# A change to a kernel

A Trainium2 kernel in raw Bass. Each change is traced through the code before it is run; then its result is given, and at the end why.

## The inputs

From the reference program:

~~~python
kernel_name = 'mk_seq_postln_d1_jaxref_r8_15ba76'
_drawn_inputs = setup_inputs
def setup_inputs(seed: int=0):
    np.random.seed(seed)
    _w = jnp.asarray
    def _L0_attn_setup():
        import jax, jax.numpy as jnp
        import numpy as np
        D_MODEL = 256
        N_HEADS = 16
        SEQ_LEN = 256
        BATCH = 2
        BIAS_MAX = 8.0
        def alibi_bias(n_heads, seq_len, dtype):
            pos = jnp.arange(1 - seq_len, 1, dtype=dtype)
            m = jnp.arange(1, n_heads + 1, dtype=dtype) * (BIAS_MAX / n_heads)
            slopes = 1.0 / 2.0 ** m
            return pos[None, :] * slopes[:, None]
        key = jax.random.key(seed)
        k1, k2, k3 = jax.random.split(key, 3)
        s = 1.0 / np.sqrt(D_MODEL)
        x = jax.random.normal(k1, (BATCH, SEQ_LEN, D_MODEL), dtype=jnp.float32)
        Wqkv = jax.random.normal(k2, (3 * D_MODEL, D_MODEL), dtype=jnp.float32) * s
        b_qkv = jnp.zeros((3 * D_MODEL,), dtype=jnp.float32)
        Wout = jax.random.normal(k3, (D_MODEL, D_MODEL), dtype=jnp.float32) * s
        b_out = jnp.zeros((D_MODEL,), dtype=jnp.float32)
        return {'x': x, 'Wqkv': Wqkv, 'b_qkv': b_qkv, 'Wout': Wout, 'b_out': b_out}
    _L0_attn_in = _L0_attn_setup()
    def _L0_ffn_setup():
        import jax, jax.numpy as jnp
        import numpy as np
        TOP_K = 8
        key = jax.random.key(seed)
        k0, k1, k2, k3, k4 = jax.random.split(key, 5)
        B, S, H = (1, 128, 256)
        E, I = (64, 96)
        return {'hidden_states': jax.random.normal(k0, (B, S, H), dtype=jnp.float32), 'gate_w': jax.random.normal(k1, (E, H), dtype=jnp.float32) * 0.02, 'w1': jax.random.normal(k2, (E, H, I), dtype=jnp.float32) * 0.02, 'w3': jax.random.normal(k3, (E, H, I), dtype=jnp.float32) * 0.02, 'w2': jax.random.normal(k4, (E, I, H), dtype=jnp.float32) * 0.02}
    _L0_ffn_in = _L0_ffn_setup()
    _d = {'L0_attn_x': _L0_attn_in['x'], 'L0_attn_Wqkv': _L0_attn_in['Wqkv'], 'L0_attn_b_qkv': _L0_attn_in['b_qkv'], 'L0_attn_Wout': _L0_attn_in['Wout'], 'L0_attn_b_out': _L0_attn_in['b_out'], 'L0_ffn_gate_w': _L0_ffn_in['gate_w'], 'L0_ffn_w1': _L0_ffn_in['w1'], 'L0_ffn_w3': _L0_ffn_in['w3'], 'L0_ffn_w2': _L0_ffn_in['w2']}
    _x0 = _d['L0_attn_x']
    _d['L0_attn_x'] = jax.random.normal(jax.random.fold_in(jax.random.key(seed), 1), (2, 512, 256), dtype=_x0.dtype)
    del _x0
    return _d
def setup_inputs(seed=0):
    import zlib
    import numpy as np
    out = dict(_drawn_inputs(seed))
    spreads = {'L0_attn_b_qkv': (0.0, 0.1), 'L0_attn_b_out': (0.0, 0.1)}
    factors = {'L0_ffn_gate_w': 8.0, 'L0_ffn_w1': 8.0, 'L0_ffn_w3': 8.0, 'L0_ffn_w2': 8.0}
    for name, (base, spread) in spreads.items():
        noise = np.random.default_rng([zlib.crc32(name.encode()), seed]).standard_normal(out[name].shape)
        drawn = base * np.exp(spread * noise) if base else spread * noise
        out[name] = jnp.asarray(drawn.astype(out[name].dtype))
    for name, factor in factors.items():
        out[name] = (out[name] * factor).astype(out[name].dtype)
    return out
~~~

## The kernel

This version passes the check below. Parts that the changes do not touch are left out, as marked.

~~~python
from contextlib import ExitStack
import numpy as np
import concourse.bass as bass
from concourse import mybir
F32 = mybir.dt.float32
BF16 = mybir.dt.bfloat16
F16 = mybir.dt.float16
I32 = mybir.dt.int32
U32 = mybir.dt.uint32
ALU = mybir.AluOpType
ACT = mybir.ActivationFunctionType
AX = mybir.AxisListType
P = 128
NEG = -1.0e30
# ... lines 15 to 20 stand in the diff
    slopes = (np.float32(1.0) / np.float32(2.0) ** m).astype(np.float32)
    bias = slopes[:, None] * pos[None, :]
# ... lines 23 to 28 left out
def layer(nc, x, w_qkv, b_qkv, w_out, b_out, gate_w, w1, w3, w2, out):
    B, S, D = x.shape
    H, HD = 16, D // 16
    E, _, I = w1.shape
    TOPK = 8
    T = B * S // P
    TB = S // P
    KC = D // P
    G = 4
    UNITS = B * H // G
    NT = E + (B * S * TOPK - E) // P + 1
    ROUNDS = NT + GR
    EPS = 1e-5
    x_tiles = x.rearrange("b (t p) d -> p (b t) d", p=P)
    out_tiles = out.rearrange("b (t p) d -> (b t) p d", p=P)
    with ExitStack() as ctx:
        def sem(name):
            return ctx.enter_context(nc.semaphore(name))
        def dram(name, shape, dt):
            return nc.dram_tensor(name, shape, dt, kind="Internal").ap()
# ... lines 49 to 51 left out
        x1_d = dram("x1_d", (B * S, D), F32)
        y_d = dram("y_d", (NT * P, D), F32)
        def sb(name, shape, dt, c=ctx):
            return c.enter_context(nc.sbuf_tensor(name, shape, dt))
        w13 = sb("w13", [P, E, 2, KC, I], F32)
        X = sb("X", [P, T, D], F32)
        ident = sb("ident", [P, P], F32)
        identb = sb("identb", [P, P], BF16)
        stats = sb("stats", [P, T, 6], F32)
# ... lines 61 to 66 stand in the diff
        VH = HD + 1
        V = sb("V", [P, T, H * VH + 16], F32, att)
        WoT = sb("WoT", [P, 4, D], F32, att)
# ... lines 70 to 75 stand in the diff
        xT = sb("xT", [P, KC, B * S], F32, pro)
        qk_f = sb("qk_f", [P, 2, S], F32, pro)
        qk_r = sb("qk_r", [P, 2, S], F32, pro)
# ... lines 79 to 85 stand in the diff
        pro.close()
        PT = sb("PT", [P, PRING, 2, S], F32, att)
# ... lines 88 to 127 stand in the diff
        silu = sb("silu", [P, 2, I], F32)
        act_a = sb("act_a", [P, 2, I], F32)
        aT = sb("aT", [I, 2, P], F32)
        yo = sb("yo", [P, 4, D], F32)
        ps = ctx.enter_context(nc.psum_tensor("ps", [P, 8, 512], F32))
        x_in = [sem(f"x_in{b}") for b in range(B)]
        wqkv_in = sem("wqkv_in"); bias_in = sem("bias_in"); wo_in = sem("wo_in"); rows_in = sem("rows_in")
        consts = sem("consts"); pads = sem("pads")
        pe_job = sem("pe_job"); act_job = sem("act_job"); dve_job = sem("dve_job")
        part1 = sem("part1"); rest1 = sem("rest1"); part2 = sem("part2"); part3 = sem("part3")
        pieces_out = [sem(f"pieces_out{i}") for i in range(2)]
        stack_in = [sem(f"stack_in{i}") for i in range(4)]
# ... lines 140 to 151 stand in the diff
        a_ready = sem("a_ready"); aT_ps = sem("aT_ps"); aT_ready = sem("aT_ready"); y_ps = sem("y_ps")
        yo_ready = sem("yo_ready"); y_out = [sem(f"y_out{i}") for i in range(4)]
        row_in = [sem(f"row_in{i}") for i in range(8)]
        wk_ready = sem("wk_ready"); rows_used = sem("rows_used"); fin_ready = sem("fin_ready"); out_done = sem("out_done")
        dve_step = sem("dve_step"); pool_step = sem("pool_step")
        jobs = [("wT", 0), ("wT", 1), ("wT", 2)]
# ... lines 158 to 161 left out
        qk_jobs = [j for j in jobs if j[0] == "qk"]
        def evacuated(eng, i):
# ... lines 164 to 203 stand in the diff
        def _(sp):
            sp.dma_start(w_raw[:, :, :], w_qkv.rearrange("(r p) d -> p r d", p=P)).then_inc(wqkv_in, 16)
# ... lines 206 to 223 left out
            def read_stack(u):
                b, g = divmod(u, 4)
                for r in (4 * b + 2 * (g // 2), 4 * b + 2 * (g // 2) + 1):
                    sp.wait_ge(pieces_out[r % 2], 48 * (r // 2 + 1))
                if u >= 4:
                    sp.wait_ge(b_done, (u - 3) * 8)
                h0 = G * (g % 2)
                for dst, m in ((Qs, g // 2), (Ks, 2 + g // 2)):
                    sp.dma_start(dst[0:96, g, :, :],
                                 stack_d[b, m, h0 * HD:(h0 + G) * HD, :, :].rearrange("(h d) j t -> (d j) h t", d=HD)
                                 ).then_inc(stack_in[g], 16)
            def load_w13(n):
                e = slice(4 * n, 4 * n + 4)
                for j, w in enumerate((w1, w3)):
                    sp.dma_start(w13[:, e, j, :, :].rearrange("p e c i -> p e (c i)"),
                                 w[e].rearrange("e (p c) i -> p e (c i)", c=KC)).then_inc(w13_in, 16)
            for r in range(len(qk_jobs)):
                write_pieces(r)
# ... lines 242 to 256 stand in the diff
                    sp.dma_start(y_d[t * P:(t + 1) * P, :], yo[:, t % 4, :]).then_inc(y_out[t % 4], 16)
            for t in range(T):
# ... lines 259 to 262 left out
        def _(pool):
            n = 0
            def step(ins):
                nonlocal n
                n += 1
                ins.then_inc(pool_step, 1)
                pool.wait_ge(pool_step, n)
# ... lines 270 to 287 left out
            for r in range(len(qk_jobs)):
                pool.wait_ge(part2, r + 1)
                if r >= 2:
# ... lines 291 to 325 stand in the diff
                if i >= NG:
                    pool.wait_ge(t_ps, i + 1 - NG)
# ... lines 328 to 339 left out
        def _(act):
# ... lines 341 to 353 left out
            for i, j in enumerate(jobs):
                if j[0] in on_act:
                    job(i)
                elif j[0] == "qk":
# ... lines 358 to 362 left out
                    act.copy(qk_p[:, r % 2, 1, :], qk_r[:, r % 2, :]).then_inc(part2, 1)
                    r += 1
# ... lines 365 to 372 stand in the diff
                if n >= PRING:
# ... lines 374 to 376 left out
            def heads_out(u):
                act.wait_ge(pv_done, 8 * (u + 1))
# ... lines 379 to 405 stand in the diff
            act.copy(te_row[:, 0:NT], ps[0:1, 6, 0:NT]).then_inc(te_out, 1)
            act.wait_ge(oh_used, T * TOPK)
            act.copy(ids[:, 0:NT], ps[:, 7, 0:NT]).then_inc(ids_ready, 1)
            def round_(i):
# ... lines 410 to 413 left out
                if i >= 4:
# ... lines 415 to 418 left out
                    act.copy(yo[:, t % 4, :], ps[:, 6 + t % 2, 0:D]).then_inc(yo_ready, 1)
# ... lines 420 to 428 stand in the diff
            n_step = 0
            def step(ins):
                nonlocal n_step
                n_step += 1
                ins.then_inc(dve_step, 1)
                dve.wait_ge(dve_step, n_step)
# ... lines 435 to 442 left out
            for i, j in enumerate(jobs):
# ... lines 444 to 460 left out
                elif j[0] == "v":
                    for t in (2 * j[1], 2 * j[1] + 1):
                        if t == 0:
                            dve.wait_ge(consts, 5)
                        ins = dve.tensor_tensor(V[:, t, 0:H * VH].rearrange("p (h d) -> p h d", d=VH)[:, :, 0:HD],
# ... lines 466 to 482 stand in the diff
                step(dve.tensor_scalar(m3[:, :, 0, :], m, -1.0, None, ALU.mult))
                step(dve.scalar_tensor_tensor(out=rr, in0=m, scalar=-1.0, in1=m3[:, :, 0, :], op0=ALU.mult, op1=ALU.subtract))
                step(dve.tensor_copy(m3[:, :, 1, :], rr))
                dve.tensor_tensor(m3[:, :, 2, :], rr, m3[:, :, 1, :], ALU.subtract).then_inc(mx3_ready, 1)
            def normalise(u):
                b, g = divmod(u, 4)
                dve.wait_ge(rows_ps, u + 1)
                dve.tensor_tensor(ctxT[:, b, g, :], OT[:, :], ps[:, 7, :], ALU.mult).then_inc(ctx_ready, 1)
# ... lines 491 to 501 stand in the diff
            for q in pieces_out:
# ... lines 503 to 552 stand in the diff
            step(dve.tensor_tensor_scan(cnt[:, 1, :], onesf[:, :], cnt[:, 0, :], 0.0, ALU.mult, ALU.add))
            step(dve.tensor_tensor(cnt[:, 2, :], cnt[:, 1, :], cnt[:, 0, :], ALU.subtract))
            step(dve.tensor_scalar(cnt[:, 3, :], cnt[:, 2, :], float(P), 1.0, ALU.mult, ALU.add))
# ... lines 556 to 562 stand in the diff
                ins = dve.max(sl8[:, t, :], Sl[:, t, :])
            step(ins)
            step(dve.tensor_scalar(slot_i[:, :, :], sl8[:, :, :], -1.0, None, ALU.add))
# ... lines 566 to 579 stand in the diff
            step(dve.tensor_reduce(zs[:, 1, :], Wc[:, :, :], AX.X, ALU.add))
# ... lines 581 to 583 left out
            for t in range(T):
                ins = dve.tensor_scalar(Wc[:, t, :], Wc[:, t, :], zs[:, 3, t:t + 1], None, ALU.mult)
            step(ins)
            def round_(i):
# ... lines 588 to 595 left out
                if i >= 1:
                    t = i - 1
# ... lines 598 to 612 stand in the diff
                    n = t * TOPK + k
# ... lines 614 to 616 left out
                    dve.scalar_tensor_tensor(out=X[:, t, :], in0=rows[:, n % 8, :], scalar=wk[:, t, k:k + 1], in1=X[:, t, :],
                                             op0=ALU.mult, op1=ALU.add).then_inc(rows_used, 1)
                dve.wait_ge(rows_used, (t + 1) * TOPK)
# ... lines 620 to 626 stand in the diff
        @block.tensor
        def _(pe):
            pe.wait_ge(consts, 1)
            pe.wait_ge(wqkv_in, 16)
            for i, j in enumerate(jobs):
                kind, bank = j[0], ps[:, i % 8, :]
# ... lines 633 to 661 left out
                else:
                    for c in range(KC):
                        last = pe.transpose(bank[:, c * E:(c + 1) * E], gate_raw[:, c * P:(c + 1) * P], ident[0:E, 0:E])
                last.then_inc(pe_job, 1)
            for i in range(len(jobs) - 8, len(jobs)):
# ... lines 667 to 700 stand in the diff
                    pe.wait_ge(ot_ready, u)
                for hp in range(2):
                    n = u * 8 + 2 * kb + hp
                    pe.wait_ge(exp_done, n + 1)
                    for j in range(2):
                        h = 2 * hp + j
                        last = pe.matmul(ps[32 * h:32 * h + 32, 6, kb * P:S],
                                         V[:, b * TB + kb, (G * g + h) * VH:(G * g + h) * VH + 32],
                                         PT[:, n % PRING, j, 0:S - kb * P], start=(kb == 0), stop=(kb == TB - 1))
                    last.then_inc(pv_done, 1)
            def max_rows(u):
                pe.wait_ge(mx3_ready, u + 1)
                misc_free(pe, "T", u)
                for i in range(TB):
                    last = pe.matmul(ps[0:3 * G, 7, i * P:(i + 1) * P],
                                     mx3[:, u % 2, i, :, :].rearrange("p j h -> p (j h)"), identb[:, :], start=True, stop=True)
                last.then_inc(mT_ps, 1)
            def sums(u):
                pe.wait_ge(ot_ready, u + 1)
                misc_free(pe, "S", u)
                for i in range(TB):
# ... lines 722 to 794 stand in the diff
            e = {}
# ... lines 796 to 829 left out
def kernel(**inputs):
# ... lines 831 to 836 left out
    for name in _INS:
        a = _np.ascontiguousarray(inputs[name])
        arrays[f"in_{name}_dram"] = a
        args.append(nc.dram_tensor(f"in_{name}_dram", a.shape, _mybir.dt.from_np(a.dtype), kind="ExternalInput").ap())
# ... lines 841 to 847 left out
~~~

## The check

Each version is built for the chip and then run in the instruction-level simulator with its race detector on. The run must end, and the outputs must be finite and agree with the reference within bounds. A version can fail by a data race, a semaphore race, a deadlock, NaN or inf, wrong values, a read of memory that it has not written, or a refusal by the build. The simulator fills memory that was never written with NaN and refuses most reads of bytes that still belong to an earlier tile. The race detector takes semaphore waits and drains, with what follows from them, as order. Queue order serves between TensorE's matmuls and transposes, except in the row-tile case below; on another engine it does not order a compute instruction's write after an earlier compute instruction's read, whatever the distance. It also counts as data races, when nothing orders them, two engines on one PSUM bank and 32-partition quadrant, reads included; two matmuls from different row tiles of one tiling mode into one bank and quadrant; and two Pool instructions in which different Q7 cores both read or both write the same 16 partitions, the cores being counted from each operand's start partition. A wait on an engine's compute instruction covers its earlier compute instructions. Most reads of SBUF or PSUM bytes last written under another tensor's name are refused, padding included.

## Change 1, to the kernel above

~~~diff
--- before.py
+++ after.py
@@ -15,6 +15,7 @@
 SLOTS = 3
 GR = 4
 PRING = 4
+OR = 8
 def alibi_rows(heads, seq):
     pos = np.arange(1 - seq, 1, dtype=np.float32)
     m = np.arange(1, heads + 1, dtype=np.float32) * np.float32(8.0 / heads)
@@ -61,6 +62,18 @@
         mv = sb("mv", [P, T, 2], F32)
         rstd = sb("rstd", [P, T], F32)
         gateT = sb("gateT", [P, KC, E], F32)
+        x1T = sb("x1T", [P, 4, KC, P], F32)
+        L = sb("L", [P, T, E], F32)
+        Sl = sb("Sl", [P, T, E], F32)
+        top8 = sb("top8", [P, T, 8], F32)
+        upper = sb("upper", [P, P], BF16)
+        onesb = sb("onesb", [P, P], BF16)
+        onesf = sb("onesf", [P, E], F32)
+        iota_h = sb("iota_h", [P, P], F16)
+        tok_i = sb("tok_i", [P, T], I32)
+        tok = sb("tok", [P, T], F32)
+        te_row = sb("te_row", [1, ROUNDS], I32)
+        ids = sb("ids", [P, ROUNDS], U32)
         att = ExitStack()
         Qs = sb("Qs", [102, 4, G, S], BF16, att)
         Ks = sb("Ks", [102, 4, G, S], BF16, att)
@@ -70,6 +83,7 @@
         maskA = sb("maskA", [P, P], BF16, att)
         maskB = sb("maskB", [P, P], BF16, att)
         sumsel = sb("sumsel", [P, G], F32, att)
+        bo = sb("bo", [P, D], F32, att)
         pro = ExitStack()
         w_raw = sb("w_raw", [P, 6, D], F32, pro)
         WT = sb("WT", [P, KC, 3 * D], F32, pro)
@@ -79,7 +93,6 @@
         qk_p = sb("qk_p", [P, 2, 3, S], BF16, pro)
         bqk = sb("bqk", [P, 4], F32, pro)
         bv = sb("bv", [P, D], F32, pro)
-        bo = sb("bo", [P, D], F32, pro)
         wo_raw = sb("wo_raw", [P, KC, D], F32, pro)
         wo_pad = sb("wo_pad", [P, KC, H * 32], F32, pro)
         gate_raw = sb("gate_raw", [E, D], F32, pro)
@@ -88,40 +101,27 @@
         ctxT = sb("ctxT", [P, B, 4, S], F32, att)
         OT = sb("OT", [P, S], F32, att)
         rsum = sb("rsum", [P, TB, G], F32, att)
-        rsum32 = sb("rsum32", [P, TB, G, 32], F32, att)
         mx = sb("mx", [P, 2, TB, G], F32, att)
         mr = sb("mr", [P, 2, TB, G], F32, att)
         mx3 = sb("mx3", [P, 2, TB, 3, G], BF16, att)
         mT = sb("mT", [3 * G, 2, S], BF16, att)
         att.close()
         w2s = sb("w2s", [I, E, D], F32)
-        x1T = sb("x1T", [P, 2, KC, P], F32)
-        L = sb("L", [P, T, E], F32)
         Wc = sb("Wc", [P, T, E], F32)
-        Sl = sb("Sl", [P, T, E], F32)
         Mk = sb("Mk", [P, T, E], BF16)
-        top8 = sb("top8", [P, T, 8], F32)
         sl8 = sb("sl8", [P, T, 8], F32)
         slot_u = sb("slot_u", [P, T, 8], U32)
         slot_i = sb("slot_i", [P, T, 8], I32)
         part_i = sb("part_i", [P, 2, T, 8], I32)
         part_f = sb("part_f", [P, 2, T, 8], F32)
-        upper = sb("upper", [P, P], BF16)
-        onesb = sb("onesb", [P, P], BF16)
-        onesf = sb("onesf", [P, E], F32)
-        iota_f = sb("iota_f", [P, P], F32)
-        iota_h = sb("iota_h", [P, P], F16)
-        tok = sb("tok", [P, T], F32)
         cnt = sb("cnt", [P, 4, E], F32)
         cnt_i = sb("cnt_i", [P, 2, E], I32)
         te = sb("te", [P, E + 1], F32)
-        te_row = sb("te_row", [1, ROUNDS], I32)
-        ids = sb("ids", [P, ROUNDS], U32)
         zs = sb("zs", [P, 4, T], F32)
         wk = sb("wk", [P, T, 8], F32)
-        junk = sb("junk", [P, E], F32)
-        ohA = sb("ohA", [P, 4, P], F16)
-        ohB = sb("ohB", [P, 4, P], F16)
+        junk = sb("junk", [P, 4, E], F32)
+        ohA = sb("ohA", [P, OR, P], F16)
+        ohB = sb("ohB", [P, OR, P], F16)
         NG = 4
         gx = sb("gx", [P, NG, D], F32)
         gxT = sb("gxT", [P, 2, KC, P], F32)
@@ -140,12 +140,12 @@
         a_done = sem("a_done"); max_done = sem("max_done"); mx3_ready = sem("mx3_ready"); mT_ps = sem("mT_ps")
         mT_ready = sem("mT_ready"); mrow_in = [sem(f"mrow_in{i}") for i in range(4)]
         b_done = sem("b_done"); exp_done = sem("exp_done"); pv_done = sem("pv_done"); ot_ready = sem("ot_ready")
-        sums_ps = sem("sums_ps"); rsum_ready = sem("rsum_ready"); rsum32_ready = sem("rsum32_ready"); rows_ps = sem("rows_ps"); ctx_ready = sem("ctx_ready"); proj_ps = sem("proj_ps"); y_ready = sem("y_ready")
+        sums_ps = sem("sums_ps"); rsum_ready = sem("rsum_ready"); rows_ps = sem("rows_ps"); ctx_ready = sem("ctx_ready"); proj_ps = sem("proj_ps"); y_ready = sem("y_ready")
         ln_sd = sem("ln_sd"); ln_var = sem("ln_var"); x1_ready = sem("x1_ready"); x1_out = sem("x1_out")
         w13_in = sem("w13_in"); w2_in = sem("w2_in")
         r_xT_ps = sem("r_xT_ps"); r_xT = sem("r_xT"); r_log_ps = sem("r_log_ps"); r_log = sem("r_log")
         mask_ready = sem("mask_ready"); pos_ps = sem("pos_ps"); shifted = sem("shifted"); exps = sem("exps")
-        oh_ready = sem("oh_ready"); oh_used = sem("oh_used"); te_ready = sem("te_ready"); te_ps = sem("te_ps")
+        xb_ready = sem("xb_ready"); parts_ready = sem("parts_ready"); ohA_ready = sem("ohA_ready"); ohB_ready = sem("ohB_ready"); oh_used = sem("oh_used"); te_ready = sem("te_ready"); te_ps = sem("te_ps")
         te_out = sem("te_out"); ids_ready = sem("ids_ready")
         gx_in = [sem(f"gx_in{i}") for i in range(NG)]
         t_ps = sem("t_ps"); gxT_ready = sem("gxT_ready"); gu_ps = sem("gu_ps"); silu_ready = sem("silu_ready")
@@ -164,40 +164,37 @@
             mine = jobs[i][0] in on_act
             n = sum((j[0] in on_act) == mine for j in jobs[:i + 1])
             eng.wait_ge(act_job if mine else dve_job, n)
-        uses = []
-        for u in range(2):
-            uses += [("A", u * 8 + n) for n in range(8)]
+        uses = [("A", n) for n in range(16)]
         for u in range(UNITS):
-            for i in range(TB):
+            for n in range(8):
                 if u + 2 < UNITS:
-                    uses += [("A", (u + 2) * 8 + 2 * i + hp) for hp in range(2)]
-                uses += [("B", u * 8 + 2 * i + hp) for hp in range(2)]
-        slot_of = {use: n % SLOTS for n, use in enumerate(uses)}
+                    uses.append(("A", (u + 2) * 8 + n))
+                uses.append(("B", u * 8 + n))
+        both = len(uses) - 16
+        slot_of = {use: n % SLOTS if n < both else n % 2 for n, use in enumerate(uses)}
+        def slot_read(eng, use):
+            kind, i = use
+            eng.wait_ge(max_done if kind == "A" else exp_done, i + 1)
         def slot_free(eng, use):
-            n = uses.index(use)
-            if n >= SLOTS:
-                kind, i = uses[n - SLOTS]
-                eng.wait_ge(max_done if kind == "A" else exp_done, i + 1)
+            before = [v for v in uses[:uses.index(use)] if slot_of[v] == slot_of[use]]
+            if before:
+                slot_read(eng, before[-1])
         def slot(use):
             return ps[:, 2 * slot_of[use]:2 * slot_of[use] + 2, :]
+        misc = [("T", 0)]
+        for u in range(UNITS):
+            misc += [("T", u + 1)] if u + 1 < UNITS else []
+            misc += [("S", u - 1), ("L", u - 1)] if u else []
+        misc += [("S", UNITS - 1), ("L", UNITS - 1)]
         def misc_free(eng, kind, i):
             n = misc.index((kind, i))
             if n:
                 k, j = misc[n - 1]
-                eng.wait_ge({"T": mT_ready, "S": rsum_ready, "L": ctx_ready, "O": y_ready}[k], j + 1)
-        misc = [("T", 0)]
-        for u in range(UNITS):
-            for i in range(TB):
-                if i == 0 and u + 1 < UNITS:
-                    misc.append(("T", u + 1))
-                if i == 2 and u >= 1:
-                    misc.append(("S", u - 1))
-                if i == 3 and u >= 1:
-                    misc.append(("L", u - 1))
-                if u == 5:
-                    misc.append(("O", i))
-        misc += [("S", UNITS - 1), ("L", UNITS - 1)]
-        misc += [("O", TB + i) for i in range(TB)]
+                eng.wait_ge({"T": mT_ready, "S": rsum_ready, "L": ctx_ready}[k], j + 1)
+        def router_bank(t):
+            return ps[:, 4 + t % 2 if t < TB else 2 + t % TB, :]
+        def proj_bank(t):
+            return ps[:, 4 + t % 2 if t < TB else t % TB, 0:D]
         block = ctx.enter_context(nc.Block())
         rows = w13[:, 0:8, :, :, :].rearrange("p e j c i -> p e (j c i)")[:, :, 0:D]
         @block.sync
@@ -242,15 +239,19 @@
                 if r % 2 == 0 and 2 <= r <= 4:
                     read_stack(r - 2)
                     read_stack(r - 1)
-            for u in range(4, UNITS):
-                for n in range(4):
-                    load_w13(4 * (u - 4) + n)
-                read_stack(u)
-            sp.wait_ge(y_ready, T)
+            n = 0
+            for u in range(UNITS - 1):
+                if u < UNITS - 4:
+                    read_stack(u + 4)
+                for k in range(8):
+                    if n < E // 4 and k % 2 == 0:
+                        sp.wait_ge(b_done, u * 8 + k + 1)
+                        load_w13(n)
+                        n += 1
             sp.wait_ge(x1_ready, T)
+            sp.dma_start(x1_d.rearrange("(t p) d -> p t d", p=P), X[:, :, :]).then_inc(x1_out, 16)
             for n in range(8):
                 sp.dma_start(w2s[:, 8 * n:8 * n + 8, :], w2[8 * n:8 * n + 8].rearrange("e i d -> i e d")).then_inc(w2_in, 16)
-            sp.dma_start(x1_d.rearrange("(t p) d -> p t d", p=P), X[:, :, :]).then_inc(x1_out, 16)
             for g in range(1, ROUNDS // GR):
                 for t in range(GR * g - 4, GR * g):
                     sp.wait_ge(yo_ready, t + 1)
@@ -291,35 +292,30 @@
                     pool.wait_ge(pieces_out[r % 2], 48 * (r // 2))
                 pool.tensor_tensor(qk_p[:, r % 2, 2, :], qk_r[:, r % 2, :], qk_p[:, r % 2, 1, :],
                                    ALU.subtract).then_inc(part3, 1)
-            def spread(u):
-                pool.wait_ge(rsum_ready, u + 1)
-                if u:
-                    pool.wait_ge(rows_ps, u)
-                pool.tensor_copy(rsum32[:, :, :, :], rsum[:, :, :].unsqueeze(3).broadcast_to((P, TB, G, 32))
-                                 ).then_inc(rsum32_ready, 1)
-            for u in range(UNITS):
-                pool.wait_ge(mT_ready, u + 1)
-                for j in range(3):
-                    pool.dma_start(Qs[99 + j:100 + j, u % 4, :, :], mT[G * j:G * j + G, u % 2, :]).then_inc(mrow_in[u % 4], 16)
-                if u >= 2:
-                    spread(u - 2)
-            spread(UNITS - 2)
-            spread(UNITS - 1)
-            pool.wait_ge(x1_ready, T)
+            pool.wait_ge(bias_in, 48)
+            pool.wait_ge(pe_job, jobs.index(("xT", B - 1, KC - 1)) + 1)
+            for t in range(T):
+                pool.tensor_tensor(X[:, t, :], X[:, t, :], bo[:, :], ALU.add).then_inc(xb_ready, 1)
             step(pool.memset(upper[:, :], 1.0))
             pool.affine_select(out=upper[:, :], in_=upper[:, :], compare_op=ALU.is_gt, fill=0.0, base=0,
                                pattern=[[1, P]], channel_multiplier=-1).then_inc(consts, 1)
             pool.memset(onesb[:, :], 1.0).then_inc(consts, 1)
             pool.memset(onesf[:, :], 1.0).then_inc(consts, 1)
-            pool.iota(slot_i[:, :, :].rearrange("p a b -> p (a b)")[:, 0:T], pattern=[[P, T]], base=0,
-                      channel_multiplier=1).then_inc(pool_step, 1)
+            pool.iota(tok_i[:, :], pattern=[[P, T]], base=0, channel_multiplier=1).then_inc(pool_step, 1)
             pool.memset(te_row[:, NT:ROUNDS].bitcast(F32), 0.0).then_inc(consts, 1)
             pool.memset(ids[:, NT:ROUNDS].bitcast(F32), 0.0).then_inc(consts, 1)
             pool.iota(ids[:, 0:NT].bitcast(I32), pattern=[[1, NT]], base=0, channel_multiplier=0).then_inc(pool_step, 1)
             n += 2
             pool.wait_ge(pool_step, n)
-            pool.tensor_copy(tok[:, :], slot_i[:, :, :].rearrange("p a b -> p (a b)")[:, 0:T]).then_inc(consts, 1)
+            pool.tensor_copy(tok[:, :], tok_i[:, :]).then_inc(consts, 1)
             pool.tensor_copy(iota_h[:, :], ids[:, 0:NT].bitcast(I32)).then_inc(consts, 1)
+            pool.wait_ge(parts_ready, 1)
+            for n in range(T * TOPK):
+                t, k = divmod(n, TOPK)
+                if n >= OR:
+                    pool.wait_ge(oh_used, n - OR + 1)
+                pool.tensor_scalar(ohA[:, n % OR, :], iota_h[:, :], part_f[:, 0, t, k:k + 1], None,
+                                   ALU.is_equal).then_inc(ohA_ready, 1)
             pool.wait_ge(x1_out, 16)
             pool.wait_ge(ids_ready, 1)
             for i in range(ROUNDS):
@@ -365,8 +361,12 @@
             def max_rows(u):
                 act.wait_ge(mT_ps, u + 1)
                 if u >= 2:
-                    act.wait_ge(mrow_in[(u - 2) % 4], 48 * ((u - 2) // 4 + 1))
+                    act.wait_ge(mrow_in[(u - 2) % 4], 16 * 3 * ((u - 2) // 4 + 1))
                 act.copy(mT[:, u % 2, :], ps[0:3 * G, 7, :]).then_inc(mT_ready, 1)
+            def max_rows_out(u):
+                act.wait_ge(mT_ready, u + 1)
+                for j in range(3):
+                    act.dma_start(Qs[99 + j:100 + j, u % 4, :, :], mT[G * j:G * j + G, u % 2, :]).then_inc(mrow_in[u % 4], 16)
             def probs(u, kb, hp):
                 n = u * 8 + 2 * kb + hp
                 act.wait_ge(b_done, n + 1)
@@ -379,27 +379,42 @@
                 if u >= 1:
                     act.wait_ge(ctx_ready, u)
                 act.copy(OT[:, :], ps[:, 6, :]).then_inc(ot_ready, 1)
+            def deviation(b):
+                act.wait_ge(ln_var, b + 1)
+                act.activation(rstd[:, b * TB:(b + 1) * TB], rstd[:, b * TB:(b + 1) * TB], ACT.Sqrt).then_inc(ln_sd, 1)
+            def token_columns(t):
+                act.wait_ge(r_xT_ps, t + 1)
+                if t >= 4:
+                    act.wait_ge(r_log_ps, t - 3)
+                act.copy(x1T[:, t % 4, :, :].rearrange("p c n -> p (c n)"), router_bank(t)[:, 0:KC * P]).then_inc(r_xT, 1)
             act.wait_ge(pe_job, len(jobs))
             act.wait_ge(part3, len(qk_jobs))
             for q in pieces_out:
                 act.wait_ge(q, 48 * len(qk_jobs) // 2)
             max_rows(0)
+            max_rows_out(0)
             for u in range(UNITS):
-                if u + 1 < UNITS:
-                    max_rows(u + 1)
                 for kb in range(TB):
                     for hp in range(2):
                         probs(u, kb, hp)
+                    if kb == 0 and u + 1 < UNITS:
+                        max_rows(u + 1)
+                        max_rows_out(u + 1)
                     if kb == 0 and u >= 1:
                         heads_out(u - 1)
+                    if u == UNITS - 1:
+                        if kb == 0:
+                            deviation(0)
+                        elif kb == 2:
+                            token_columns(0)
+                            token_columns(1)
+                        elif kb == 3:
+                            token_columns(2)
+                            token_columns(3)
             heads_out(UNITS - 1)
-            act.wait_ge(ln_var, 1)
-            act.activation(rstd[:, :], rstd[:, :], ACT.Sqrt).then_inc(ln_sd, 1)
-            for t in range(T):
-                act.wait_ge(r_xT_ps, t + 1)
-                if t >= 2:
-                    act.wait_ge(r_log_ps, t - 1)
-                act.copy(x1T[:, t % 2, :, :].rearrange("p c n -> p (c n)"), ps[:, t % 2, 0:KC * P]).then_inc(r_xT, 1)
+            deviation(1)
+            for t in range(TB, T):
+                token_columns(t)
             act.wait_ge(shifted, 1)
             act.activation(Wc[:, :, :], Wc[:, :, :], ACT.Exp).then_inc(exps, 1)
             act.wait_ge(te_ps, 1)
@@ -420,9 +435,8 @@
             for g in range(ROUNDS // GR):
                 for i in range(GR * g, GR * g + GR):
                     round_(i)
-            act.wait_ge(ln_var, 2)
             for t in range(T):
-                act.wait_ge(ln_var, t + 2)
+                act.wait_ge(ln_var, t + 3)
                 act.activation(rstd[:, t:t + 1], rstd[:, t:t + 1], ACT.Sqrt).then_inc(ln_sd, 1)
         @block.vector
         def _(dve):
@@ -466,17 +480,13 @@
                                                 bank[:, (t % 2) * D:(t % 2) * D + D].rearrange("p (h d) -> p h d", d=HD),
                                                 bv[:, :].rearrange("p (h d) -> p h d", d=HD), ALU.add)
                     ins.then_inc(dve_job, 1)
-            for t in range(T):
-                ins = dve.tensor_tensor(X[:, t, :], X[:, t, :], bo[:, :], ALU.add)
-            step(ins)
-            def row_max(u, i):
-                for hp in range(2):
-                    n = u * 8 + 2 * i + hp
-                    dve.wait_ge(a_done, n + 1)
-                    if i == 0 and hp == 0 and u >= 2:
-                        dve.wait_ge(mT_ps, u - 1)
-                    dve.tensor_reduce(mx[:, u % 2, i, 2 * hp:2 * hp + 2], slot(("A", n))[:, :, 0:(i + 1) * P],
-                                      AX.X, ALU.max).then_inc(max_done, 1)
+            def row_max(u, i, hp):
+                n = u * 8 + 2 * i + hp
+                dve.wait_ge(a_done, n + 1)
+                if i == 0 and hp == 0 and u >= 2:
+                    dve.wait_ge(mT_ps, u - 1)
+                dve.tensor_reduce(mx[:, u % 2, i, 2 * hp:2 * hp + 2], slot(("A", n))[:, :, 0:(i + 1) * P],
+                                  AX.X, ALU.max).then_inc(max_done, 1)
             def max_parts(u):
                 m, rr, m3 = mx[:, u % 2], mr[:, u % 2], mx3[:, u % 2]
                 dve.wait_ge(max_done, 8 * (u + 1))
@@ -491,11 +501,31 @@
             def invert(u):
                 dve.wait_ge(sums_ps, u + 1)
                 if u:
-                    dve.wait_ge(rsum32_ready, u)
+                    dve.wait_ge(rows_ps, u)
                 dve.reciprocal(rsum[:, :, :].rearrange("p t h -> p (t h)"), ps[:, 7, 0:TB * G]).then_inc(rsum_ready, 1)
             def residual(t):
                 dve.wait_ge(proj_ps, t + 1)
-                dve.tensor_tensor(X[:, t, :], ps[:, 7, 0:D], X[:, t, :], ALU.add).then_inc(y_ready, 1)
+                dve.wait_ge(xb_ready, t + 1)
+                dve.tensor_tensor(X[:, t, :], proj_bank(t), X[:, t, :], ALU.add).then_inc(y_ready, 1)
+                dve.wait_ge(y_ready, t + 1)
+                step(dve.bn_stats(stats[:, t, :], X[:, t, :]))
+            def variance(b):
+                for t in range(b * TB, (b + 1) * TB):
+                    ins = dve.bn_aggr(mv[:, t, :], stats[:, t, :])
+                step(ins)
+                dve.tensor_scalar(rstd[:, b * TB:(b + 1) * TB], mv[:, b * TB:(b + 1) * TB, 1], EPS, None, ALU.add).then_inc(ln_var, 1)
+            def first_norm(b):
+                dve.wait_ge(ln_sd, b + 1)
+                step(dve.reciprocal(rstd[:, b * TB:(b + 1) * TB], rstd[:, b * TB:(b + 1) * TB]))
+                for t in range(b * TB, (b + 1) * TB):
+                    dve.tensor_scalar(X[:, t, :], X[:, t, :], mv[:, t, 0:1], rstd[:, t:t + 1],
+                                      ALU.subtract, ALU.mult).then_inc(x1_ready, 1)
+            def route(t):
+                dve.wait_ge(r_log_ps, t + 1)
+                step(dve.tensor_copy(L[:, t, :], router_bank(t)[:, 0:E]))
+                step(dve.max(top8[:, t, :], L[:, t, :]))
+                dve.match_replace(out=Sl[:, t, :], in_to_replace=top8[:, t, :], in_values=L[:, t, :],
+                                  imm_value=-3.0e38).then_inc(r_log, 1)
             dve.wait_ge(pe_job, len(jobs))
             dve.wait_ge(act_job, sum(j[0] in on_act for j in jobs))
             dve.wait_ge(part3, len(qk_jobs))
@@ -503,50 +533,41 @@
                 dve.wait_ge(q, 48 * len(qk_jobs) // 2)
             for u in range(2):
                 for i in range(TB):
-                    row_max(u, i)
+                    row_max(u, i, 0)
+                    row_max(u, i, 1)
                 max_parts(u)
             for u in range(UNITS):
                 for i in range(TB):
                     if u + 2 < UNITS:
-                        row_max(u + 2, i)
+                        row_max(u + 2, i, 0)
                     if i == 2 and u >= 1:
                         invert(u - 1)
                     if i == 3 and u >= 1:
                         normalise(u - 1)
-                    if u == 5:
+                    if u + 2 < UNITS:
+                        row_max(u + 2, i, 1)
+                    if u == UNITS - 2:
                         residual(i)
                 if u + 2 < UNITS:
                     max_parts(u + 2)
+                if u == UNITS - 2:
+                    variance(0)
+                    first_norm(0)
+            for t in range(TB):
+                route(t)
             invert(UNITS - 1)
             normalise(UNITS - 1)
-            for i in range(TB):
-                residual(TB + i)
-            def statistics(t):
-                step(dve.bn_stats(stats[:, t, :], X[:, t, :]))
-                dve.bn_aggr(mv[:, t, :], stats[:, t, :])
-            dve.wait_ge(y_ready, T)
-            for t in range(T):
-                step(dve.bn_stats(stats[:, t, :], X[:, t, :]))
-            for t in range(T):
-                ins = dve.bn_aggr(mv[:, t, :], stats[:, t, :])
-            step(ins)
-            dve.tensor_scalar(rstd[:, :], mv[:, :, 1], EPS, None, ALU.add).then_inc(ln_var, 1)
-            dve.wait_ge(ln_sd, 1)
-            step(dve.reciprocal(rstd[:, :], rstd[:, :]))
-            for t in range(T):
-                dve.tensor_scalar(X[:, t, :], X[:, t, :], mv[:, t, 0:1], rstd[:, t:t + 1],
-                                  ALU.subtract, ALU.mult).then_inc(x1_ready, 1)
-            for t in range(T):
-                dve.wait_ge(r_log_ps, t + 1)
-                step(dve.tensor_copy(L[:, t, :], ps[:, 2 + t % 2, 0:E]))
-                step(dve.max(top8[:, t, :], L[:, t, :]))
-                dve.match_replace(out=Sl[:, t, :], in_to_replace=top8[:, t, :], in_values=L[:, t, :],
-                                  imm_value=-3.0e38).then_inc(r_log, 1)
+            for t in range(TB, T):
+                residual(t)
+            variance(1)
+            first_norm(1)
+            for t in range(TB, T):
+                route(t)
             dve.wait_ge(r_log, T)
             dve.tensor_tensor(Mk[:, :, :], Sl[:, :, :], L[:, :, :], ALU.not_equal).then_inc(mask_ready, 1)
             dve.tensor_tensor(Wc[:, :, :], L[:, :, :], top8[:, :, 0:1].broadcast_to((P, T, E)), ALU.subtract).then_inc(shifted, 1)
             dve.wait_ge(pos_ps, 2)
-            step(dve.tensor_scalar(cnt_i[:, 0, :], ps[:, 5, 0:E], float(P - 1), None, ALU.add))
+            step(dve.tensor_scalar(cnt_i[:, 0, :], ps[:, 1, 0:E], float(P - 1), None, ALU.add))
             step(dve.tensor_scalar(cnt_i[:, 1, :], cnt_i[:, 0, :], 7, None, ALU.logical_shift_right))
             step(dve.tensor_copy(cnt[:, 0, :], cnt_i[:, 1, :]))
             dve.wait_ge(consts, 12)
@@ -556,7 +577,7 @@
             step(dve.tensor_scalar(te[:, 0:E], cnt[:, 1, :], tok[:, 0:1], None, ALU.is_le))
             step(dve.tensor_reduce(te[:, E:E + 1], te[:, 0:E], AX.X, ALU.add))
             dve.tensor_scalar(te[:, 0:1], te[:, E:E + 1], float(E - 1), None, ALU.min).then_inc(te_ready, 1)
-            step(dve.tensor_tensor(Sl[:, :, :], ps[:, 4, :].rearrange("p (t e) -> p t e", e=E),
+            step(dve.tensor_tensor(Sl[:, :, :], ps[:, 0, :].rearrange("p (t e) -> p t e", e=E),
                                    cnt[:, 3:4, :].broadcast_to((P, T, E)), ALU.add))
             step(dve.tensor_tensor(Sl[:, :, :], Sl[:, :, :], Mk[:, :, :], ALU.mult))
             for t in range(T):
@@ -566,14 +587,14 @@
             dve.tensor_copy(slot_u[:, :, :], slot_i[:, :, :])
             dve.tensor_scalar(part_i[:, 0], slot_i[:, :, :], P - 1, None, ALU.bitwise_and)
             step(dve.tensor_scalar(part_i[:, 1], slot_i[:, :, :], 7, None, ALU.logical_shift_right))
-            step(dve.tensor_copy(part_f[:, :, :, :], part_i[:, :, :, :]))
+            dve.tensor_copy(part_f[:, :, :, :], part_i[:, :, :, :]).then_inc(parts_ready, 1)
+            dve.wait_ge(parts_ready, 1)
             for n in range(T * TOPK):
                 t, k = divmod(n, TOPK)
-                if n >= 4:
-                    dve.wait_ge(oh_used, n - 3)
-                dve.tensor_scalar(ohA[:, n % 4, :], iota_h[:, :], part_f[:, 0, t, k:k + 1], None, ALU.is_equal)
-                dve.tensor_scalar(ohB[:, n % 4, :], iota_h[:, :], part_f[:, 1, t, k:k + 1], tok[:, t:t + 1],
-                                  ALU.is_equal, ALU.mult).then_inc(oh_ready, 1)
+                if n >= OR:
+                    dve.wait_ge(oh_used, n - OR + 1)
+                dve.tensor_scalar(ohB[:, n % OR, :], iota_h[:, :], part_f[:, 1, t, k:k + 1], tok[:, t:t + 1],
+                                  ALU.is_equal, ALU.mult).then_inc(ohB_ready, 1)
             dve.wait_ge(exps, 1)
             step(dve.tensor_reduce(zs[:, 0, :], Wc[:, :, :], AX.X, ALU.add))
             step(dve.tensor_tensor(Wc[:, :, :], Wc[:, :, :], Mk[:, :, :], ALU.mult))
@@ -598,15 +619,16 @@
                     dve.wait_ge(silu_ready, t + 1)
                     dve.tensor_tensor(act_a[:, t % 2, :], silu[:, t % 2, :], ps[:, 2 + t % 2, I:2 * I],
                                       ALU.mult).then_inc(a_ready, 1)
+                if i % 2 == 0 and i < 2 * T * TOPK:
+                    t, k = divmod(i // 2, TOPK)
+                    if i >= 8:
+                        dve.wait_ge(wk_ready, i // 2 - 3)
+                    dve.scalar_tensor_tensor(out=junk[:, i // 2 % 4, :], in0=Sl[:, t, :], scalar=sl8[:, t, k:k + 1],
+                                             in1=Wc[:, t, :], op0=ALU.is_equal, op1=ALU.mult,
+                                             accum_out=wk[:, t, k:k + 1]).then_inc(wk_ready, 1)
             for g in range(ROUNDS // GR):
                 for i in range(GR * g, GR * g + GR):
                     round_(i)
-            for t in range(T):
-                for k in range(TOPK):
-                    if k or t:
-                        dve.wait_ge(wk_ready, t * TOPK + k)
-                    dve.scalar_tensor_tensor(out=junk[:, :], in0=Sl[:, t, :], scalar=sl8[:, t, k:k + 1], in1=Wc[:, t, :],
-                                             op0=ALU.is_equal, op1=ALU.mult, accum_out=wk[:, t, k:k + 1]).then_inc(wk_ready, 1)
             dve.wait_ge(wk_ready, T * TOPK)
             for t in range(T):
                 for k in range(TOPK):
@@ -620,7 +642,7 @@
                 step(dve.bn_stats(stats[:, t, :], X[:, t, :]))
                 step(dve.bn_aggr(mv[:, t, :], stats[:, t, :]))
                 dve.tensor_scalar(rstd[:, t:t + 1], mv[:, t, 1:2], EPS, None, ALU.add).then_inc(ln_var, 1)
-                dve.wait_ge(ln_sd, t + 2)
+                dve.wait_ge(ln_sd, t + 3)
                 step(dve.reciprocal(rstd[:, t:t + 1], rstd[:, t:t + 1]))
                 dve.tensor_scalar(X[:, t, :], X[:, t, :], mv[:, t, 0:1], rstd[:, t:t + 1],
                                   ALU.subtract, ALU.mult).then_inc(fin_ready, 1)
@@ -667,34 +689,32 @@
                 evacuated(pe, i)
             pe.wait_ge(consts, 5)
             pe.wait_ge(rows_in, 32)
-            def scores_A(u, i):
+            def scores_A(u, i, hp):
                 s = u % 4
-                if i == 0:
+                if i == 0 and hp == 0:
                     pe.wait_ge(stack_in[s], 32 * (u // 4 + 1))
-                for hp in range(2):
-                    n = u * 8 + 2 * i + hp
-                    slot_free(pe, ("A", n))
-                    dst = slot(("A", n))
-                    for j in range(2):
-                        h = 2 * hp + j
-                        pe.matmul(dst[:, j, 0:(i + 1) * P], Qs[0:99, s, h, i * P:(i + 1) * P], Ks[0:99, s, h, 0:(i + 1) * P],
-                                  start=True, stop=False)
-                        last = pe.matmul(dst[:, j, i * P:(i + 1) * P], identb[:, :], maskA[:, :], start=False, stop=True)
-                    last.then_inc(a_done, 1)
-            def scores_B(u, kb):
+                n = u * 8 + 2 * i + hp
+                slot_free(pe, ("A", n))
+                dst = slot(("A", n))
+                for j in range(2):
+                    h = 2 * hp + j
+                    pe.matmul(dst[:, j, 0:(i + 1) * P], Qs[0:99, s, h, i * P:(i + 1) * P], Ks[0:99, s, h, 0:(i + 1) * P],
+                              start=True, stop=False)
+                    last = pe.matmul(dst[:, j, i * P:(i + 1) * P], identb[:, :], maskA[:, :], start=False, stop=True)
+                last.then_inc(a_done, 1)
+            def scores_B(u, kb, hp):
                 s = u % 4
-                if kb == 0:
+                if kb == 0 and hp == 0:
                     pe.wait_ge(mrow_in[s], 48 * (u // 4 + 1))
-                for hp in range(2):
-                    n = u * 8 + 2 * kb + hp
-                    slot_free(pe, ("B", n))
-                    dst = slot(("B", n))
-                    for j in range(2):
-                        h = 2 * hp + j
-                        pe.matmul(dst[:, j, 0:S - kb * P], Ks[:, s, h, kb * P:(kb + 1) * P], Qs[:, s, h, kb * P:S],
-                                  start=True, stop=False)
-                        last = pe.matmul(dst[:, j, 0:P], identb[:, :], maskB[:, :], start=False, stop=True)
-                    last.then_inc(b_done, 1)
+                n = u * 8 + 2 * kb + hp
+                slot_free(pe, ("B", n))
+                dst = slot(("B", n))
+                for j in range(2):
+                    h = 2 * hp + j
+                    pe.matmul(dst[:, j, 0:S - kb * P], Ks[:, s, h, kb * P:(kb + 1) * P], Qs[:, s, h, kb * P:S],
+                              start=True, stop=False)
+                    last = pe.matmul(dst[:, j, 0:P], identb[:, :], maskB[:, :], start=False, stop=True)
+                last.then_inc(b_done, 1)
             def values(u, kb):
                 b, g = divmod(u, 4)
                 if kb == 0 and u:
@@ -722,73 +742,98 @@
                     last = pe.matmul(ps[:, 7, G * i:G * i + G], OT[:, i * P:(i + 1) * P], sumsel[:, :], start=True, stop=True)
                 last.then_inc(sums_ps, 1)
             def factors(u):
-                pe.wait_ge(rsum32_ready, u + 1)
                 misc_free(pe, "L", u)
                 for i in range(TB):
-                    last = pe.transpose(ps[:, 7, i * P:(i + 1) * P], rsum32[:, i, :, :].rearrange("p h r -> p (h r)"), ident[:, :])
+                    for h in range(G):
+                        last = pe.matmul(ps[32 * h:32 * h + 32, 7, i * P:(i + 1) * P],
+                                         rsum[:, i, h:h + 1].broadcast_to((P, 32)), ident[:, :], start=True, stop=True)
                 last.then_inc(rows_ps, 1)
             def project(t):
                 b = t // TB
                 pe.wait_ge(ctx_ready, 4 * (b + 1))
-                misc_free(pe, "O", t)
+                if t < 2:
+                    slot_read(pe, [v for v in uses if slot_of[v] == 2][-1])
+                elif t < TB:
+                    pe.wait_ge(y_ready, t - 1)
                 for g in range(4):
-                    last = pe.matmul(ps[:, 7, 0:D], ctxT[:, b, g, (t % TB) * P:(t % TB + 1) * P], WoT[:, g, :],
+                    last = pe.matmul(proj_bank(t), ctxT[:, b, g, (t % TB) * P:(t % TB + 1) * P], WoT[:, g, :],
                                      start=(g == 0), stop=(g == 3))
                 last.then_inc(proj_ps, 1)
+            def turn(t):
+                pe.wait_ge(x1_ready, t + 1)
+                if t >= 2:
+                    pe.wait_ge(r_log, min(t - 1, TB))
+                for c in range(KC):
+                    last = pe.transpose(router_bank(t)[:, c * P:(c + 1) * P], X[:, t, c * P:(c + 1) * P], ident[:, :])
+                last.then_inc(r_xT_ps, 1)
+            def logits(t):
+                pe.wait_ge(r_xT, t + 1)
+                for c in range(KC):
+                    last = pe.matmul(router_bank(t)[:, 0:E], x1T[:, t % 4, c, :], gateT[:, c, :], start=(c == 0), stop=(c == KC - 1))
+                last.then_inc(r_log_ps, 1)
             for i in range(TB):
-                scores_A(0, i)
+                for hp in range(2):
+                    scores_A(0, i, hp)
             for i in range(TB):
-                scores_A(1, i)
-            max_rows(0)
+                if i == 2:
+                    max_rows(0)
+                for hp in range(2):
+                    scores_A(1, i, hp)
             for u in range(UNITS):
                 for i in range(TB):
+                    for hp in range(2):
+                        if u + 2 < UNITS:
+                            scores_A(u + 2, i, hp)
+                        scores_B(u, i, hp)
                     if i == 0 and u + 1 < UNITS:
                         max_rows(u + 1)
-                    if u + 2 < UNITS:
-                        scores_A(u + 2, i)
-                    scores_B(u, i)
                     if i:
                         values(u, i - 1)
+                    elif u:
+                        values(u - 1, TB - 1)
+                    if i == 1 and u >= 1:
+                        sums(u - 1)
                     if i == 2 and u >= 1:
-                        sums(u - 1)
-                    if i == 3 and u >= 1:
                         factors(u - 1)
-                    if u == 5:
+                    if u == UNITS - 2:
                         project(i)
-                values(u, TB - 1)
+                    if u == UNITS - 1:
+                        if i == 1:
+                            turn(0)
+                            turn(1)
+                        elif i == 2:
+                            logits(0)
+                            logits(1)
+                        elif i == 3:
+                            turn(2)
+                            turn(3)
+            values(UNITS - 1, TB - 1)
+            logits(2)
+            logits(3)
             sums(UNITS - 1)
             factors(UNITS - 1)
-            for i in range(TB):
-                project(TB + i)
-            pe.wait_ge(y_ready, T)
-            for t in range(T):
-                pe.wait_ge(x1_ready, t + 1)
-                if t >= 2:
-                    pe.wait_ge(r_xT, t - 1)
-                for c in range(KC):
-                    last = pe.transpose(ps[:, t % 2, c * P:(c + 1) * P], X[:, t, c * P:(c + 1) * P], ident[:, :])
-                last.then_inc(r_xT_ps, 1)
-                pe.wait_ge(r_xT, t + 1)
-                if t >= 2:
-                    pe.wait_ge(r_log, t - 1)
-                for c in range(KC):
-                    last = pe.matmul(ps[:, 2 + t % 2, 0:E], x1T[:, t % 2, c, :], gateT[:, c, :], start=(c == 0), stop=(c == KC - 1))
-                last.then_inc(r_log_ps, 1)
+            for t in range(TB, T):
+                project(t)
+            for t in range(TB, T):
+                turn(t)
+            for t in range(TB, T):
+                logits(t)
             pe.wait_ge(consts, 12)
             pe.wait_ge(mask_ready, 1)
             for t in range(T):
                 for q in range(t + 1):
-                    last = pe.matmul(ps[:, 4, t * E:(t + 1) * E], upper[:, :] if q == t else onesb[:, :], Mk[:, q, :],
+                    last = pe.matmul(ps[:, 0, t * E:(t + 1) * E], upper[:, :] if q == t else onesb[:, :], Mk[:, q, :],
                                      start=(q == 0), stop=(q == t))
             last.then_inc(pos_ps, 1)
             for q in range(T):
-                last = pe.matmul(ps[:, 5, 0:E], onesb[:, :], Mk[:, q, :], start=(q == 0), stop=(q == T - 1))
+                last = pe.matmul(ps[:, 1, 0:E], onesb[:, :], Mk[:, q, :], start=(q == 0), stop=(q == T - 1))
             last.then_inc(pos_ps, 1)
             pe.wait_ge(te_ready, 1)
             pe.matmul(ps[0:1, 6, 0:NT], te[:, 0:1], ident[:, :], start=True, stop=True).then_inc(te_ps, 1)
             for n in range(T * TOPK):
-                pe.wait_ge(oh_ready, n + 1)
-                pe.matmul(ps[:, 7, 0:NT], ohA[:, n % 4, :], ohB[:, n % 4, :], start=(n == 0),
+                pe.wait_ge(ohA_ready, n + 1)
+                pe.wait_ge(ohB_ready, n + 1)
+                pe.matmul(ps[:, 7, 0:NT], ohA[:, n % OR, :], ohB[:, n % OR, :], start=(n == 0),
                           stop=(n == T * TOPK - 1)).then_inc(oh_used, 1)
             pe.wait_ge(te_out, 1)
             pe.wait_ge(w13_in, 16 * 2 * E // 4)
~~~

### Trace

1. Hunks, in order.
- OR = 8 is added.
- x1T (now four deep), L, Sl, top8, upper, onesb, onesf, iota_h, tok, te_row, ids and the new tok_i move ahead of `att`. bo moves from `pro` to `att`.
- rsum32 and iota_f go. junk gets 4 slots, ohA and ohB get 8.
- Semaphores: rsum32_ready and oh_ready go; xb_ready, parts_ready, ohA_ready and ohB_ready come.
- The slot map changes to per-hp order with two slots for the last 16 uses. The misc list loses "O". router_bank and proj_bank appear.
- SP: stack reads and w13 loads are re-paced, and x1_out goes before w2.
- Pool: adds bo, builds constants early, makes ohA. The mT DMAs move to Activation.
- Activation: deviation, token_columns and max_rows are re-placed.
- Vector: residual with statistics, two-half norm, route, ohB, wk inside the rounds.
- PE: factors by broadcast matmul, project, turn and logits inside the last units; position sums in banks 0 and 1.

2. Does it fit? The limit is about 208 KiB.
- Outer level: 108064 (w13 98304, X 8192, small ones 1568) + 10592 (x1T 4096, L and Sl 4096, five of 256, tok and tok_i 64, te_row and ids 1056) = 118656.
- att head: Qs and Ks 32768, V 9216, WoT 4096, masks 512, sumsel 16, bo 1024 = 47632, so 166288.
- pro: 6144+6144+8192+4096+4096+6144+16+1024+2048+4096+1024 = 43024, so 209312.
- att tail: 16384+16384+2048+64+128+128+192+2048 = 37376, so 203664.
- Final phase: 65536 for w2s, 24964 for the rest, so 209156.
All three fit with over 3 KiB left, and 32-byte rounding adds little.

3. Slots. uses has 16 + 6·16 + 2·8 = 128 entries and `both` = 112. Index 17 (B0) follows index 14 and needs A14's max. Index 19 (B1) needs A16's max. Index 20 (A18) needs B0's exp. In mid run B(n) needs the max of A(n-1), and A(n) needs the exp of B(n-2). Index 112 (B48) goes to slot 0, last used by index 111 (B47). Index 113 goes to slot 1, last used by 109 (B46). `before[-1]` finds both. Slot 2's last use is index 110, A63, and project(0) and project(1) wait max_done 64. Banks 4 and 5 are free from there on.

4. Can the new interleaving stall? Unit u:
- PE ends i=0 with max_rows(u+1) and values(u-1,3).
- Activation runs two probs, max_rows(u+1), then heads_out(u-1) on pv_done 8u.
- PE at i=1 runs scores, then values(u,0) on ot_ready u, then sums(u-1).
- At i=2 Vector does row_max hp0, then invert(u-1). PE's B at i=2, hp1 needs only the hp0 max.
- factors(u-1) then runs before A at i=3. Vector's normalise comes after row_max(.,3,0), whose score follows factors in PE order.
PT: n waits pv_done n-3; n=48 needs 45, and values(5,2) has reached 46. misc order T7, S5, L5, S6, L6, S7, L7 equals PE's order. No cycle.

5. Start. max_rows(0) sits after scores (1,0) and (1,1). n=11 needs max_done 9, made after max_parts(0), which needs only unit 0. row_max(2,0,0) waits mT_ps 1. Closed.

6. SP: read_stack(4) waits b_done 8, read_stack(7) waits 32, and PE first wants stack 7 in unit 5. w13 loads number 16 within units 0 to 3, so the total of 512 is reached. Qs rows 99 to 101 for unit 4 are written by Activation after it waited for b_done in unit 3, past scores_B(0). Each mrow_in group is 48 and waited in full.

7. Unit 6. project(2) waits y_ready 1, project(3) waits 2. At i=2 Vector does invert(5) before residual(2), while PE does factors(5) before project(2): consistent. variance(0) makes ln_var 1, then first_norm(0) waits ln_sd 1. Activation gives that in unit 7 at kb=0, after heads_out(6), which needs ctx_ready 6 (normalise(5), already past) and pv_done 56 (PE at i=0). B56 and B57 need nothing from Vector that is still pending. Closed.

8. Unit 7.
- turn(0) and turn(1) wait x1_ready 1 and 2, which follow the residual reads of banks 4 and 5.
- factors(6) waits invert(6), which precedes route.
- logits(0) waits r_xT 1, from Activation at kb=2, after probs 60 and 61, whose pv_done needs (57, 58) come from values(7,0).
- turn(2) waits r_log 1, from route(0) after normalise(6), whose rows_ps 7 was issued at i=2.
- logits(2) and logits(3) come after values(7,3), and Activation has copied both at kb=3.
- invert(7) follows route(3), and PE's logits(3) precedes sums(7). No cycle.

9. Second half. project(4..7) uses banks 0 to 3. PE waited exp_done 64 in values(7,3), so those banks are read out. turn(4..7) uses banks 2, 3, 4, 5. x1_ready 5 follows every residual, and min(t-1, 4) gives r_log 4 before bank 4 at t=6, past route(2). x1T slot 0 at t=4 waits r_log_ps 1. Banks 0 and 1 for the position sums follow mask_ready. Vector reads them before ohB_ready, so later PE rounds come after.

10. factors: stationary rsum[:, i, h] repeated 32 times, moving ident, gives rsum of token n on rows 32h..32h+31, the old transposed layout. Each h owns its own quadrant, so a start flag clears only bits there. rsum is rewritten after `dve.wait_ge(rows_ps, u)`. The Trainium skill states no rule against a zero step on this operand; legality of the form is a small remaining doubt.

11. Pool. The bo add waits bias_in 48 and the last xT job; residual waits xb_ready t+1. The job tuple and the bias DMAs are in left-out lines. Constants add 7 to consts, to 12. The first five increments are left out too. Suspicion: ohA reads iota_h, copied by Pool with no Pool wait between. Vector waited consts 12 before parts_ready 1, and Pool waits parts_ready, so the copy is complete. Slot reuse: n=8 waits oh_used 1 on both engines, and PE waits both ready semaphores. Rebinding n matters only to a later `step`, and none is printed.

12. Do early writes hit att memory? Everything written before the att readers end (x1T, L, Sl, top8, constants) lies outside att. w2s starts after x1_ready 8, which follows project(7), the last att reader. ohA, Wc and Mk come later still.

13. Counts. ln_var is 2, then final token t makes t+3; both waits say t+3. wk: even i from 0 to 126 gives 64 within 132 rounds. junk slot m%4 waits wk_ready m-3. `dve.wait_ge(y_ready, t + 1)` precedes bn_stats, and `step` precedes the in-place norm.

14. Forecast. No step leads to a fault. The riskiest new access is the router transpose into banks 4 and 5 during unit 7, closed by `pe.wait_ge(r_log, min(t - 1, TB))` together with x1_ready. Remaining doubt lies with the broadcast stationary operand and the left-out const and job lines. A pass is expected.

Verdict before the run: it passes the check (chance of passing: 82 in 100).

### Result

The version passed the check.

## Why change 1 passed

A near version failed with a data race:

~~~text
RaceCondition: Single-core race (core 0)
READ(rstd) without proper synchronization with prior op WRITE(rstd) which is DVE instruction #770, but this READ is only synchronized with DVE instructions through #769.
Prior Instruction I-4134 : DVE TensorScalarPtr wait:S[dve_step]>=73 out=[dt.float32@rstd_set:[[8, 128], [1, 1]]] in=[dt.float32@mv_set+1:[[16, 128], [1, 1]], 0.00001] op0=AluOpType.add reverse0=False op1=AluOpType.bypass reverse1=False apply_transpose=False is_tensor_scalar_addr=False is_scalar_tensor_tensor=False is_tensor_tensor_scan=False negate_second_output=False  update:S[ln_var]++1
[cut]
~~~

From that version to this one:

~~~diff
--- before.py
+++ after.py
@@ -643,5 +643,5 @@
                 step(dve.bn_aggr(mv[:, t, :], stats[:, t, :]))
                 dve.tensor_scalar(rstd[:, t:t + 1], mv[:, t, 1:2], EPS, None, ALU.add).then_inc(ln_var, 1)
-                dve.wait_ge(ln_sd, t + 2)
+                dve.wait_ge(ln_sd, t + 3)
                 step(dve.reciprocal(rstd[:, t:t + 1], rstd[:, t:t + 1]))
                 dve.tensor_scalar(X[:, t, :], X[:, t, :], mv[:, t, 0:1], rstd[:, t:t + 1],
~~~

The place that could most easily break is the count on `ln_sd`. The first norm is now taken in halves: the two `variance` calls leave `ln_var` at 2 and the two `deviation` calls leave `ln_sd` at 2, where the single pass left each at 1 before. Final token t therefore raises both to t + 3. The Activation queue waits `act.wait_ge(ln_var, t + 3)` and Vector waits `dve.wait_ge(ln_sd, t + 3)`.

The near version kept `dve.wait_ge(ln_sd, t + 2)`. At t = 0 that asks for 2, which `first_norm(1)` had already waited for. The reciprocal is then ordered neither after the new Sqrt nor after Vector's own add of EPS. The message names that add, DVE instruction #770: a write of one rstd column at offset 0 with `ln_var` as its update, so t = 0. The reader is likely the reciprocal.

With t + 3 the chain is closed: the add raises `ln_var`, the Sqrt waits for it and raises `ln_sd`, and the reciprocal waits for that. The deciding rule is the check's: semaphore waits, with what follows from them, give order. The VectorE page says the same of the chip: its DRAIN does not make a same-engine read after write safe. The near version on a chip: not run.

The trace in hindsight. The forecast was right. Step 13 decided it: `ln_var` stands at 2 before the final tokens, so both waits must say t + 3, the very line the near version has wrong.

Step 3 is false in its general rule, "B(n) needs the max of A(n-1), and A(n) needs the exp of B(n-2)". While A jobs are interleaved, B(n) sits at index 17 + 2n and, from n = 1 on, needs A(n+15); from n = 18 on, A(n) needs B(n-18). Its examples (B0 with A14, B1 with A16, A18 with B0) are right.

The step 2 totals recount exactly. Step 4's PT wait rests on a left-out line, as do step 11's bias and job lines and its first five `consts` increments. The pass settles, for build and simulator, step 10's doubt about the repeated stationary operand.

To carry over. When a one-time step on a counting semaphore is split in two, recount every later wait on it and on its partner; with an offset left one short, the first such wait is already met and orders nothing.
